# A change to a kernel

A Trainium2 kernel in raw Bass. Each change is traced through the code before it is run; then its result is given, and at the end why.

## The inputs

The reference program's inputs, by name, type and shape:

~~~text
r_dense_t: float32 [512, 256]
ids: int32 [512, 26]
tbl_0: float32 [1000, 64]
tbl_1: float32 [125000, 64]
tbl_2: float32 [1000, 64]
tbl_3: float32 [12500, 64]
tbl_4: float32 [12500, 64]
tbl_5: float32 [12500, 64]
tbl_6: float32 [1000, 64]
tbl_7: float32 [12500, 64]
tbl_8: float32 [1000, 64]
tbl_9: float32 [1250, 64]
tbl_10: float32 [125000, 64]
tbl_11: float32 [1250, 64]
tbl_12: float32 [1250, 64]
tbl_13: float32 [1000, 64]
tbl_14: float32 [1000, 64]
tbl_15: float32 [1250, 64]
tbl_16: float32 [1000, 64]
tbl_17: float32 [1250, 64]
tbl_18: float32 [125000, 64]
tbl_19: float32 [1000, 64]
tbl_20: float32 [1250, 64]
tbl_21: float32 [1000, 64]
tbl_22: float32 [12500, 64]
tbl_23: float32 [1000, 64]
tbl_24: float32 [1000, 64]
tbl_25: float32 [1000, 64]
W_top1: float32 [768, 512]
b_top1: float32 [512]
W_top2: float32 [512, 256]
b_top2: float32 [256]
W_top3: float32 [256, 1]
L0_rec_Wd: float32 [128, 256]
L0_rec_gd: float32 [128]
L0_rec_bd: float32 [128]
L0_rec_Ws: float32 [128, 64]
L0_rec_gs: float32 [128]
L0_rec_bs: float32 [128]
L0_rec_Wsi: float32 [32, 26]
L0_rec_gsi: float32 [32]
L0_rec_bsi: float32 [32]
L0_rec_Wl: float32 [512, 528]
L0_rec_gl: float32 [512]
L0_rec_bl: float32 [512]
~~~

## The kernel

This version passes the check below. Parts that the changes do not touch are left out, as marked.

~~~python
from contextlib import ExitStack
import numpy as np
import concourse.bass as bass
from concourse import mybir
ALU = mybir.AluOpType
ACT = mybir.ActivationFunctionType
AX = mybir.AxisListType
F32 = mybir.dt.float32
I32 = mybir.dt.int32
P = 128
VOCAB = [1000, 125000, 1000, 12500, 12500, 12500, 1000, 12500, 1000, 1250, 125000, 1250, 1250, 1000,
         1000, 1250, 1000, 1250, 125000, 1000, 1250, 1000, 12500, 1000, 1000, 1000]
NF = len(VOCAB)
D = 64
EW = 128
PR = 32
B = 512
CHUNKS = B // P
HALF = P // 2
TILES = HALF * NF // P
QUARTERS = 4
QB = HALF // QUARTERS
SLOTS = CHUNKS * QUARTERS
SPAN = 6
MAXD = 512
USED = 384
DENSE = 256
H1 = 512
H2 = 256
BANDS = 4
BAND = PR // BANDS
MOMENTS = PR + 2
KU = USED // P
KD = DENSE // P
EPS = 1e-5
def pair_pieces():
    pieces, at = [], 0
    for band in (0, 1, 3, 2):
        pair, end = BAND * BAND * band, PR * BAND
        while pair < end:
            number = min(end - pair, P - at % P)
            pieces.append((at // P, at % P, band, pair, number))
            at, pair = at + number, pair + number
    assert at % P == 0
    return pieces
PIECES = pair_pieces()
KZ = PIECES[-1][0] + 1
MOVES = 16 * (len(PIECES) + 1)
LAST_BY_SP = [piece for piece in PIECES if piece[0] % 2 == 0]
LAST_BY_ACT = [piece for piece in PIECES if piece[0] % 2 == 1]
def first_sample(t):
    return P * t // NF
def tiles_of(q):
    end = [-(-(q1 + 1) * QB * NF // P) for q1 in range(QUARTERS)]
    begin = end[q - 1] if q else 0
    return begin, end[q] - begin
def mix_parts(q):
    parts = []
    for t in range(TILES):
        lo = max(q * QB, first_sample(t))
        hi = min((q + 1) * QB, (P * (t + 1) - 1) // NF + 1)
        if lo < hi:
            parts.append((t, lo - first_sample(t), lo - q * QB, hi - lo))
    return parts
PACK = {}
# ... lines 66 to 69 left out
PACKED = max(end for _, end in PACK.values())
PAIR_PACK = {}
# ... lines 72 to 75 left out
PAIR_COLUMNS = max(end for _, end in PAIR_PACK.values())
def tower(nc, table, ids, offs, small, row_w, owner, dense_t, wd_t, pairs, wl, w1, w2, z_dram, s_dram, out):
    with ExitStack() as ctx:
        def sb(name, shape, dt=F32):
            return ctx.enter_context(nc.sbuf_tensor(name, shape, dt))
        def psum(name, shape):
            return ctx.enter_context(nc.psum_tensor(name, shape, F32))
        def sem(name):
            return ctx.enter_context(nc.semaphore(name))
        turn_ps = psum("turn_ps", [P, 512])
        quad_ps = psum("quad_ps", [P, 512])
        mix_ps = psum("mix_ps", [P, 512])
        dots_ps = psum("dots_ps", [P, 512])
        proj_ps = psum("proj_ps", [P, 2, 512])
        o_ps = psum("o_ps", [P, 512])
        o_turn_ps = psum("o_turn_ps", [P, 512])
        dense_ps = [o_ps[:], o_turn_ps[:], o_ps[:], o_turn_ps[:]]
        x_ps = dots_ps
        xsum_ps = dots_ps
        moment_ps = o_ps[0:MOMENTS, :]
        h1_ps = [quad_ps[:], mix_ps[:], turn_ps[:], proj_ps[:, 0, :]]
        h2_ps = [dots_ps[:], proj_ps[:, 1, :]]
        h2_last_ps = o_turn_ps
        h1_early_ps = o_turn_ps
        y_ps = dots_ps[0:1, P * (CHUNKS - 1):P * CHUNKS]
        y_early_ps = turn_ps[0:1, :]
        ids_sb = sb("ids_sb", [P, CHUNKS * TILES * 2], I32)
        offs_sb = sb("offs_sb", [P, CHUNKS * TILES * 2], I32)
        rows_sb = sb("rows_sb", [P, CHUNKS * TILES * 2], I32)
        e_rows = sb("e_rows", [P, CHUNKS, TILES, 2 * D])
        e_unit = sb("e_unit", [P, TILES, 2 * D])
        e_cols = sb("e_cols", [P, 2, 4 * P])
        e_prod = sb("e_prod", [P, 4 * 2, D])
        var_n = sb("var_n", [P, 8])
        std_n = sb("std_n", [P, 8])
# ... lines 111 to 118 left out
        moments = sb("moments", [MOMENTS, CHUNKS, 4, PR])
        z_pairs = sb("z_pairs", [P, KZ, 4, PR])
        moment_cols = sb("moment_cols", [MOMENTS, P])
        z_last = sb("z_last", [P, KZ, 4, PR])
        moment_last = sb("moment_last", [MOMENTS, P])
        small_sb = sb("small_sb", [P, PACKED])
# ... lines 125 to 169 left out
        h1_dense = sb("h1_dense", [P, H1 // P, B])
# ... lines 171 to 182 left out
        mixed, f_ready, projected, sq_ready, ssq_ready, stdp_ready = (
            sem(n) for n in ("mixed", "f_ready", "projected", "sq_ready", "ssq_ready", "stdp_ready"))
        y_ready, x_placed, dotted, z_saved, z_moved = (
            sem(n) for n in ("y_ready", "x_placed", "dotted", "z_saved", "z_moved"))
# ... lines 187 to 198 left out
        h1_done, h1_ready, h2_done, h2_ready, top_done, y_done = (
            sem(n) for n in ("h1_done", "h1_ready", "h2_done", "h2_ready", "top_done", "y_done"))
        early_done, early_added, top_early_done, y_early_done = (
            sem(n) for n in ("early_done", "early_added", "top_early_done", "y_early_done"))
        block = ctx.enter_context(nc.Block())
        def place(s):
            return s // QUARTERS, s % QUARTERS
        def wait(eng, semaphore, count):
            if not isinstance(count, int) or count > 0:
                eng.wait_ge(semaphore, count)
        def is_last(chunk):
            return isinstance(chunk, int) and chunk == CHUNKS - 1
        def o_turned_to(chunk, j):
            if is_last(chunk) and j == KU - 1:
                return h1_ps[H1 // P - 1][:, 0:P]
            return o_turn_ps[:, P * j:P * (j + 1)]
        def read_piece(eng, chunk, pairs_on_rows, piece, semaphore):
            t, row, band, pair, number = piece
            eng.dma_start(pairs_on_rows[row:row + number, t, :, :],
                          z_dram[chunk, band, :, :].rearrange("(k p) (c g) -> (p c) k g", k=4, g=PR)[pair:pair + number, :, :]
                          ).then_inc(semaphore, 16)
        def read_moments(eng, chunk, semaphore):
            eng.dma_start(moments[0:PR, chunk, :, :], s_dram[chunk, :, :].rearrange("(k p) g -> p k g", k=4)
                          ).then_inc(semaphore, 16)
        @block.sync
        def _(sp):
# ... lines 225 to 240 left out
            def write_z(chunk):
                sp.wait_ge(z_saved, chunk * QUARTERS + QUARTERS)
                mine = z_mine[:, bass.ds(chunk, 1), :, :]
                sp.dma_start(z_dram[bass.ds(chunk, 1), :, :, :].rearrange("s b p n -> p (s b) n"),
                             mine[:, :, 1:PR + 1, :].rearrange("p s (b c) g -> p (s b) (c g)", b=BANDS)).then_inc(z_out, 16)
                sp.dma_start(s_dram[bass.ds(chunk, 1), :, :].rearrange("s p g -> p (s g)"),
                             mine[:, :, 0, :].rearrange("p s g -> p (s g)")).then_inc(z_out, 16)
                sp.wait_ge(z_out, chunk * 32 + 32)
            def read_z(chunk):
                for piece in PIECES:
                    read_piece(sp, chunk, z_pairs, piece, z_moved)
                read_moments(sp, chunk, z_moved)
# ... lines 253 to 259 left out
            last = CHUNKS - 1
            sp.wait_ge(z_saved, SLOTS)
            sp.dma_start(z_dram[last, :, :, :].rearrange("b p n -> p b n"),
                         z_mine[:, last, 1:PR + 1, :].rearrange("p (b c) g -> p b (c g)", b=BANDS)).then_inc(z_last_out, 16)
# ... lines 264 to 267 left out
            read_moments(sp, last, s_last_in)
            sp.wait_ge(y_early_done, 1)
            sp.wait_ge(y_done, 1)
            sp.dma_start(out, y_out[:]).then_inc(out_done, 16)
            sp.wait_ge(out_done, 16)
        @block.gpsimd
        def _(pool):
            pool.memset(ones[:], 1.0).then_inc(consts, 1)
            pool.memset(eps[:], EPS).then_inc(consts, 1)
            pool.memset(gram[:], 0.0).then_inc(consts, 1)
            pool.memset(proj_w[:], 0.0).then_inc(consts, 1)
            pool.memset(feats[:, :, :, 0], 1.0).then_inc(consts, 1)
            pool.wait_ge(rows_ready, 1)
            def after_round(i):
                if i >= 1:
                    pool.wait_ge(dotted, i)
                elif i == 0:
                    pool.wait_ge(mixed, 1)
            for chunk in range(CHUNKS):
                for q in range(QUARTERS):
                    after_round(chunk * QUARTERS + q - 2)
                    t0, nt = tiles_of(q)
                    for t in range(t0, t0 + nt):
                        for ab in range(2):
                            col = (chunk * TILES + t) * 2 + ab
                            pool.indirect_dma_start(
                                out=e_rows[:, chunk, t, D * ab:D * (ab + 1)], out_offset=None, in_=table,
                                in_offset=bass.IndirectOffsetOnAxis(ap=rows_sb[:, col:col + 1], axis=0),
                            ).then_inc(gathered[chunk][q], 16)
        @block.tensor
        def _(pe):
# ... lines 299 to 301 left out
            pe.matmul(quad_ps[:, 0:PR], ones[0:NF, :], wsi_c[:], start=True, stop=True).then_inc(prep_pe, 1)
            pe.transpose(turn_ps[:, 0:D], ws_c[:], eye_sb[0:D, 0:D]).then_inc(prep_pe, 1)
            pe.wait_ge(prep_act, 2)
            pe.matmul(mix_ps[:, 0:D], ws_rows[:].rearrange("p a d -> p (a d)"), ws_rows[:, 0, :], start=True,
# ... lines 306 to 313 left out
            def top_dense(j):
                if j >= 2:
                    pe.wait_ge(dense_saved, j - 1)
                for c in range(KD):
                    mm = pe.matmul(dense_ps[j], w1_sb[:, KU + c, P * j:P * (j + 1)], dense_sb[:, c, :],
                                   start=(c == 0), stop=(c == KD - 1))
                mm.then_inc(dense_done, 1)
            pe.wait_ge(w1_dense_in, 16)
            top_dense(0)
            pe.wait_ge(prep_act, 6)
            pe.matmul(proj_ps[:, 1, :], ones[:], x_sq[:], start=True, stop=True).then_inc(prep_pe, 1)
            def sum_x():
                pe.wait_ge(x_ready, 1)
                pe.matmul(xsum_ps[:], ones[:], x_sb[:], start=True, stop=True).then_inc(xsum_done, 1)
            def weigh_moments(first, number):
                pe.wait_ge(wl_in, 16 * 3)
                pe.wait_ge(pick_ready, 1)
                pe.wait_ge(dense_saved, H1 // P)
                for c in range(first, first + number):
                    mm = pe.matmul(moment_ps, pick[:, c, :], wl_sb[:, c, :], start=(c == 0), stop=(c == KZ - 1))
                if first + number == KZ:
                    mm.then_inc(moment_done, 1)
            def turn(s):
                chunk, q = place(s)
                t0, nt = tiles_of(q)
                pe.wait_ge(gathered[chunk][q], 32 * nt)
                wait(pe, cols_ready, s)
                for t in range(nt):
                    mm = pe.transpose(turn_ps[:, P * t:P * (t + 1)], e_rows[:, chunk, t0 + t, :], eye_sb)
                mm.then_inc(turned, 1)
            def mix(s):
                _, q = place(s)
                pe.wait_ge(unit_ready, s + 1)
                wait(pe, f_ready, 2 * s)
                for n, (t, lo, at, number) in enumerate(mix_parts(q)):
                    mm = pe.matmul(mix_ps[:, PR * at:PR * (at + number)], e_unit[:, t, :],
                                   mixw_sb[:, t, lo:lo + number, :].rearrange("k b p -> k (b p)"),
                                   start=(n == 0), stop=(n == len(mix_parts(q)) - 1), skip_group_check=True)
                mm.then_inc(mixed, 1)
            def quad(s):
                _, q = place(s)
                _, nt = tiles_of(q)
                pe.wait_ge(cols_ready, s + 1)
                wait(pe, var_ready, s)
                for t in range(nt):
                    mm = pe.matmul(quad_ps[:, P * t:P * (t + 1)], e_cols[:, q % 2, P * t:P * (t + 1)], gram[:],
                                   start=True, stop=True)
                mm.then_inc(quad_done, 1)
            def dots(s):
                _, q = place(s)
                if s == 0:
                    pe.wait_ge(xsum_saved, 1)
                pe.wait_ge(y_ready, 2 * s + 2)
                pe.wait_ge(x_placed, s + 1)
                wait(pe, z_saved, s)
                for g in range(2 * QB // 4):
                    for k in range(4):
                        f = feats[:, q % 2, 4 * g + k, :]
                        mm = pe.matmul(dots_ps[PR * k:PR * (k + 1), (PR + 1) * g:(PR + 1) * (g + 1)], f[:, 2:PR + 2],
                                       f[:, 0:PR + 1], start=True, stop=True)
                mm.then_inc(dotted, 1)
            def project(s, ab):
                _, q = place(s)
                wait(pe, y_ready, 2 * s - 1 + ab)
                pe.wait_ge(f_ready, 2 * s + ab + 1)
                pe.matmul(proj_ps[:, ab, :], proj_w[:], f_sb[:, q % 2, ab, :], start=True,
                          stop=True).then_inc(projected, 1)
            def linear(chunk, part=range(KZ + 1)):
                pe.wait_ge(wl_ready, KZ)
                pe.wait_ge(moment_ready, 1)
                wait(pe, o_scaled, chunk)
                if not is_last(chunk):
                    pe.wait_ge(z_moved, chunk * MOVES + MOVES)
                pairs_on_rows, moments_on_rows = (z_last, moment_last) if is_last(chunk) else (z_pairs, moment_cols)
                for c in part:
                    if is_last(chunk) and c < KZ:
                        pe.wait_ge(z_last_in[c], 16 * sum(piece[0] == c for piece in PIECES))
                    if c < KZ:
                        pe.matmul(o_ps[:], pairs_on_rows[:, c, :, :].rearrange("p k g -> p (k g)"), wl_sb[:, c, :],
                                  start=(c == 0), stop=False)
                    else:
                        pe.wait_ge(moments_ready, chunk + 1)
                        pe.matmul(o_ps[:], moments_on_rows[:], moment_w[:], start=False, stop=True).then_inc(o_done, 1)
            def turn_o(chunk):
                pe.wait_ge(o_scaled, chunk + 1)
                wait(pe, o_saved, chunk)
                if chunk == 1:
                    pe.wait_ge(early_added, 2)
                if chunk == 2:
                    pe.wait_ge(early_added, 3)
                if is_last(chunk):
                    pe.wait_ge(h1_summed, H1 // P)
                for j in range(KU):
                    mm = pe.transpose(o_turned_to(chunk, j), o_unit[:, P * j:P * (j + 1)], eye_sb)
                mm.then_inc(o_turned, 1)
            def top_1(j, first, number):
                for c in range(KU):
                    mm = pe.matmul(h1_ps[j][:, P * first:P * (first + number)], w1_sb[:, c, P * j:P * (j + 1)],
                                   o_sb[:, c, P * first:P * (first + number)], start=(c == 0), stop=(c == KU - 1))
                return mm
            def top_early(chunk, j):
                pe.wait_ge(w1_in, 16)
                pe.wait_ge(o_saved, chunk + 1)
                for c in range(KU):
                    mm = pe.matmul(h1_early_ps[:, P * j:P * (j + 1)], w1_sb[:, c, P * j:P * (j + 1)],
                                   o_sb[:, c, P * chunk:P * (chunk + 1)], start=(c == 0), stop=(c == KU - 1))
                return mm
            for i in range(SLOTS - 1):
                turn(i)
                if i >= 1:
                    project(i - 1, 0)
                quad(i)
                if i >= 1:
                    project(i - 1, 1)
                if i in (6, 10, 14):
                    linear(i // 4 - 1, range(0, 2))
                if i in (7, 11):
                    linear(i // 4 - 1, range(3, 5))
                if i in (8, 12):
                    turn_o(i // 4 - 2)
                if i in (9, 13):
                    top_early(i // 4 - 2, 0)
                    top_early(i // 4 - 2, 1)
                mix(i)
                if i == 1:
                    sum_x()
                if i < 3:
                    top_dense(i + 1)
                if i == 3:
                    weigh_moments(0, 3)
                if i == 4:
                    weigh_moments(3, KZ - 3)
                if i in (6, 10, 14):
                    linear(i // 4 - 1, range(2, 3))
                if i in (7, 11):
                    linear(i // 4 - 1, range(5, KZ + 1))
                if i in (9, 13):
                    top_early(i // 4 - 2, 2).then_inc(early_done, 1)
                if i == 10:
                    top_early(0, 3).then_inc(early_done, 1)
                if i == SLOTS - 2:
                    project(i, 0)
                    project(i, 1)
                if i >= 1:
                    dots(i - 1)
            last = SLOTS - 1
            turn(last)
            linear(CHUNKS - 2, range(3, 4))
            quad(last)
            linear(CHUNKS - 2, range(4, KZ + 1))
            dots(last - 1)
            mix(last)
            project(last, 0)
            project(last, 1)
            pe.wait_ge(w1_in, 16)
            pe.wait_ge(var_ready, SLOTS)
            pe.wait_ge(cols_ready, SLOTS)
            turn_o(CHUNKS - 2)
            pe.wait_ge(o_saved, CHUNKS - 1)
            pe.wait_ge(f_ready, 2 * SLOTS)
            for j in range(2):
                top_1(j, CHUNKS - 2, 1).then_inc(h1_done, 1)
            dots(last)
            top_1(2, CHUNKS - 2, 1).then_inc(h1_done, 1)
            top_1(3, 1, CHUNKS - 2).then_inc(h1_done, 1)
            def top_2(first, number, turn, part=range(H1 // P)):
                for c in part:
                    pe.wait_ge(h1_ready, H1 // P * turn + c + 1)
                    for j in range(H2 // P):
                        to = (h2_last_ps[:, P * j:P * (j + 1)] if turn else h2_ps[j][:, P * first:P * (first + number)])
                        mm = pe.matmul(to, w2_sb[:, c, P * j:P * (j + 1)],
                                       h1_sb[:, c, P * first:P * (first + number)],
                                       start=(c == 0 and not (turn and j)),
                                       stop=(c == H1 // P - 1), skip_group_check=True)
                        if c == H1 // P - 1:
                            mm.then_inc(h2_done, 1)
            def top_3(first, number, turn):
                pe.wait_ge(h2_ready, H2 // P * (turn + 1))
                for c in range(H2 // P):
                    mm = pe.matmul(y_ps if turn else y_early_ps[:, P * first:P * (first + number)], w3_sb[:, c:c + 1],
                                   h2_sb[:, c, P * first:P * (first + number)], start=(c == 0), stop=(c == H2 // P - 1))
                return mm
            pe.wait_ge(w2_in, 16)
            pe.wait_ge(z_saved, SLOTS)
            top_2(0, CHUNKS - 1, 0)
            linear(CHUNKS - 1)
            top_3(0, CHUNKS - 1, 0).then_inc(top_early_done, 1)
            turn_o(CHUNKS - 1)
            pe.wait_ge(o_saved, CHUNKS)
            pe.wait_ge(o_saved_dve, 1)
            for j in range(H1 // P):
                if j == 2:
                    pe.wait_ge(y_early_done, 1)
                top_1(j, CHUNKS - 1, 1).then_inc(h1_done, 1)
            top_2(CHUNKS - 1, 1, 1)
            top_3(CHUNKS - 1, 1, 1).then_inc(top_done, 1)
        @block.scalar
        def _(act):
            act.wait_ge(consts, 5)
            act.activation(x_std[:, 0:1], eps[:, 0:1], ACT.Sqrt)
            act.wait_ge(small_in, 16)
            act.wait_ge(prep_pe, 1)
            for half in range(2):
                for ab in range(2):
# ... lines 518 to 520 left out
            act.wait_ge(prep_pe, 2)
            act.copy(ws_rows[:], turn_ps[:, 0:D].unsqueeze(1).to_broadcast([P, 2, D])).then_inc(prep_act, 1)
            act.activation(ws_grows[:], turn_ps[:, 0:D], ACT.Copy, scale=gs_sb[:, 0:1]).then_inc(prep_act, 1)
            act.wait_ge(prep_pe, 3)
            act.copy(gram[0:D, 0:D], mix_ps[0:D, 0:D])
# ... lines 526 to 531 left out
            act.wait_ge(prep_pe, 6)
            act.activation(x_std[:], proj_ps[:, 1, :], ACT.Sqrt, bias=eps[:, 0:1], scale=1.0 / EW).then_inc(prep_act, 1)
            def save_dense(j):
                act.wait_ge(dense_done, j + 1)
                act.copy(h1_dense[:, j, :], dense_ps[j]).then_inc(dense_saved, 1)
            save_dense(0)
            def square(s, ab):
                wait(act, ssq_ready, 2 * (s - 1) + ab + 1)
                act.wait_ge(projected, 2 * s + ab + 1)
                act.activation(y_sq[:, QB * ab:QB * (ab + 1), :].rearrange("p b q -> p (b q)"),
                               proj_ps[:, ab, :], ACT.Square).then_inc(sq_ready, 1)
            def save_cols(s):
                _, q = place(s)
                _, nt = tiles_of(q)
                act.wait_ge(turned, s + 1)
                wait(act, quad_done, s - 1)
                act.copy(e_cols[:, q % 2, 0:P * nt], turn_ps[:, 0:P * nt]).then_inc(cols_ready, 1)
            def save_f(s):
                _, q = place(s)
                act.wait_ge(mixed, s + 1)
                wait(act, projected, 2 * s - 2)
                for ab in range(2):
                    act.copy(f_sb[0:D, q % 2, ab, :], mix_ps[D * ab:D * (ab + 1), :]).then_inc(f_ready, 1)
            def root_n(s):
                act.wait_ge(var_ready, s + 1)
                act.activation(std_n[:], var_n[:], ACT.Sqrt, bias=eps[:, 0:1], scale=1.0 / EW).then_inc(std_ready, 1)
            def root_p(s):
                act.wait_ge(ssq_ready, 2 * s + 2)
                act.activation(std_p[:], var_p[:], ACT.Sqrt, bias=eps[:, 0:1], scale=1.0 / PR).then_inc(stdp_ready, 1)
            def place_x(s):
                chunk, q = place(s)
                act.wait_ge(x_ready, 1)
                wait(act, dotted, s - 1)
                x = x_sb[:].rearrange("p (s k q a i) -> p s k q a i", s=CHUNKS, k=4, q=QUARTERS, a=2)
                for ab in range(2):
                    src = x[:, bass.ds(chunk, 1), :, q, ab, :].rearrange("p s k i -> p (s i) k")
                    last = act.copy(feats[:, q % 2, QB * ab:QB * (ab + 1), 1].rearrange("p (i k) -> p i k", k=4), src)
                last.then_inc(x_placed, 1)
            def save_z(s):
                chunk, q = place(s)
                act.wait_ge(dotted, s + 1)
                n = 2 * QB // 4
                act.copy(z_mine[:, bass.ds(chunk, 1), :, n * q:n * (q + 1)].rearrange("p s c g -> p (s c) g"),
                         dots_ps[:, 0:(PR + 1) * n].rearrange("p (g c) -> p c g", c=PR + 1)).then_inc(z_saved, 1)
            def save_xsum():
                act.wait_ge(xsum_done, 1)
                act.copy(moments[PR:PR + 1, :, :, :].rearrange("p s k g -> p (s k g)"),
                         xsum_ps[PR:PR + 1, :]).then_inc(xsum_saved, 1)
            def save_moment_w():
                act.wait_ge(moment_done, 1)
                act.activation(moment_w[:], moment_ps, ACT.Copy, scale=gsi_m[0:MOMENTS, :]).then_inc(moment_saved, 1)
            def gain_wl(first, number):
                act.wait_ge(wl_mean_ready, 1)
                act.wait_ge(moment_done, 1)
                for c in range(first, first + number):
                    act.activation(wl_sb[:, c, :], wl_sb[:, c, :], ACT.Identity, bias=wl_bias[:, c:c + 1],
                                   scale=wl_gain[:, c:c + 1]).then_inc(wl_ready, 1)
            def take_moments(chunk):
                if is_last(chunk):
                    act.wait_ge(s_last_in, 16)
                else:
                    act.wait_ge(z_moved, chunk * MOVES + MOVES)
                    wait(act, o_done, chunk)
                act.copy((moment_last if is_last(chunk) else moment_cols)[:],
                         moments[:, chunk, :, :].rearrange("p k g -> p (k g)")).then_inc(moments_ready, 1)
            def square_o(chunk):
                act.wait_ge(o_done, chunk + 1)
                act.activation(o_sq[:], o_ps[:], ACT.Square, accum_out=o_var[:]).then_inc(osq_done, 1)
            def root_o(chunk):
                act.wait_ge(osq_done, chunk + 1)
                act.activation(o_std[:], o_var[:], ACT.Sqrt, bias=eps[:, 0:1], scale=1.0 / MAXD).then_inc(ostd_done, 1)
            def scale_o(chunk):
                act.wait_ge(orstd_done, chunk + 1)
                act.activation(o_unit[:], o_ps[:, 0:USED], ACT.Copy, scale=o_rstd[:, 0:1]).then_inc(o_scaled, 1)
            def save_o(chunk):
                act.wait_ge(o_turned, chunk + 1)
                for j in range(KU - 1 if is_last(chunk) else KU):
                    last_copy = act.activation(o_sb[:, j, P * chunk:P * (chunk + 1)], o_turned_to(chunk, j),
                                               ACT.Identity, bias=bl_sb[:, j:j + 1], scale=gl_sb[:, j:j + 1])
                last_copy.then_inc(o_saved, 1)
            def end_round(i):
                square(i, 1)
                place_x(i)
                root_p(i)
            for i in range(SLOTS - 1):
                save_cols(i)
                if i >= 1:
                    square(i - 1, 0)
                root_n(i)
                if i >= 1:
                    end_round(i - 1)
                save_f(i)
                if i == 1:
                    save_xsum()
                if i < 3:
                    save_dense(i + 1)
                if i == 4:
                    save_moment_w()
                if i == 5:
                    gain_wl(0, KZ)
                if i in (6, 10, 14):
                    take_moments((i - 6) // 4)
                if i in (7, 11):
                    square_o(i // 4 - 1)
                    root_o(i // 4 - 1)
                    scale_o(i // 4 - 1)
                if i in (8, 12):
                    save_o(i // 4 - 2)
                if i == SLOTS - 2:
                    square(i, 0)
                    end_round(i)
                if i >= 1:
                    save_z(i - 1)
            last = SLOTS - 1
            save_cols(last)
            root_n(last)
            place_x(last)
            square_o(CHUNKS - 2)
            root_o(CHUNKS - 2)
            save_f(last)
            save_z(last - 1)
            square(last, 0)
            square(last, 1)
            root_p(last)
            save_o(CHUNKS - 2)
            save_z(last)
            act.wait_ge(z_saved, SLOTS)
            act.dma_start(s_dram[CHUNKS - 1, :, :], z_mine[:, CHUNKS - 1, 0, :]).then_inc(s_last_out, 16)
            def relu_1(j, first, number, turn):
                act.wait_ge(early_added, 3)
                act.wait_ge(h1_summed, H1 // P * turn + j + 1)
                at = slice(P * first, P * (first + number))
                act.activation(h1_sb[:, j, at], h1_dense[:, j, at], ACT.Relu,
                               bias=b1_sb[:, j:j + 1]).then_inc(h1_ready, 1)
            def relu_2(j, first, number, turn):
                act.wait_ge(h2_done, H2 // P * 2 if turn else j + 1)
                at = slice(P * first, P * (first + number))
                act.activation(h2_sb[:, j, at], h2_last_ps[:, P * j:P * (j + 1)] if turn else h2_ps[j][:, at], ACT.Relu,
                               bias=b2_sb[:, j:j + 1]).then_inc(h2_ready, 1)
            for j in range(3):
                relu_1(j, 0, CHUNKS - 1, 0)
            act.wait_ge(z_last_out, 16)
            for piece in LAST_BY_ACT:
                read_piece(act, CHUNKS - 1, z_last, piece, z_last_in[piece[0]])
            relu_1(3, 0, CHUNKS - 1, 0)
            relu_2(0, 0, CHUNKS - 1, 0)
            take_moments(CHUNKS - 1)
            square_o(CHUNKS - 1)
            root_o(CHUNKS - 1)
            scale_o(CHUNKS - 1)
            save_o(CHUNKS - 1)
            for j in range(H1 // P):
                relu_1(j, CHUNKS - 1, 1, 1)
            for j in range(H2 // P):
                relu_2(j, CHUNKS - 1, 1, 1)
            act.wait_ge(top_done, 1)
            act.copy(y_out[:, P * (CHUNKS - 1):B], y_ps).then_inc(y_done, 1)
        @block.vector
        def _(dve):
            links = [0]
            def link(instruction):
                links[0] += 1
                instruction.then_inc(chain, 1)
                dve.wait_ge(chain, links[0])
            def centre(out, in_, mean, width):
                link(dve.tensor_reduce(mean, in_, AX.X, ALU.add))
                link(dve.tensor_scalar(mean, mean, 1.0 / width, None, ALU.mult))
                return dve.tensor_tensor(out, in_, mean.unsqueeze(2).to_broadcast(list(in_.shape)), ALU.subtract)
            dve.wait_ge(ids_in, 32)
            dve.tensor_tensor(rows_sb[:], ids_sb[:], offs_sb[:], ALU.add).then_inc(rows_ready, 1)
            dve.wait_ge(small_in, 16)
            centre(ws_c[:].unsqueeze(1), ws_sb[0:D, :].unsqueeze(1), ws_mean[:], EW).then_inc(prep_dve, 1)
# ... lines 704 to 715 left out
            def norm_x():
                dve.wait_ge(prep_act, 7)
                link(dve.reciprocal(x_rstd[:], x_std[:]))
                link(dve.tensor_tensor(x_unit[:], x_ps[:], x_rstd[:], ALU.mult))
                dve.tensor_scalar(x_sb[:], x_unit[:], gd_sb[:, 0:1], bd_sb[:, 0:1], ALU.mult,
                                  ALU.add).then_inc(x_ready, 1)
            def variance_p(s, ab):
                wait(dve, stdp_ready, s)
                dve.wait_ge(sq_ready, 2 * s + ab + 1)
                dve.tensor_reduce(var_p[:, QB * ab:QB * (ab + 1)], y_sq[:, QB * ab:QB * (ab + 1), :], AX.X,
                                  ALU.add).then_inc(ssq_ready, 1)
            def variance_n(s):
                chunk, q = place(s)
                t0, nt = tiles_of(q)
                dve.wait_ge(quad_done, s + 1)
                wait(dve, std_ready, s)
                dve.wait_ge(gathered[chunk][q], 32 * nt)
                dve.tensor_tensor(e_prod[:, 0:2 * nt, :].rearrange("p a d -> p (a d)"), quad_ps[:, 0:P * nt],
                                  e_rows[:, chunk, t0:t0 + nt, :].rearrange("p t d -> p (t d)"), ALU.mult).then_inc(prod_done, 1)
                dve.wait_ge(prod_done, s + 1)
                dve.tensor_reduce(var_n[:, 0:2 * nt], e_prod[:, 0:2 * nt, :], AX.X, ALU.add).then_inc(var_ready, 1)
            def invert_p(s):
                dve.wait_ge(stdp_ready, s + 1)
                dve.reciprocal(rstd_p[:], std_p[:]).then_inc(rstdp_done, 1)
            def norm_p(s):
                _, q = place(s)
                wide = [P, QB, PR]
                dve.wait_ge(rstdp_done, s + 1)
                wait(dve, dotted, s - 1)
                for ab in range(2):
                    dve.tensor_tensor(feats[:, q % 2, QB * ab:QB * (ab + 1), 2:PR + 2],
                                      proj_ps[:, ab, :].rearrange("p (b q) -> p b q", q=PR),
                                      rstd_p[:, QB * ab:QB * (ab + 1)].unsqueeze(2).to_broadcast(wide),
                                      ALU.mult).then_inc(y_ready, 1)
            def norm_n(s):
                chunk, q = place(s)
                t0, nt = tiles_of(q)
                dve.wait_ge(std_ready, s + 1)
                dve.reciprocal(rstd_n[:], std_n[:]).then_inc(rstdn_done, 1)
                dve.wait_ge(rstdn_done, s + 1)
                wait(dve, mixed, s - QUARTERS + 1 + (q < QUARTERS - 1))
                dve.tensor_tensor(e_unit[:, t0:t0 + nt, :].rearrange("p t (a d) -> p (t a) d", d=D),
                                  e_rows[:, chunk, t0:t0 + nt, :].rearrange("p t (a d) -> p (t a) d", d=D),
                                  rstd_n[:, 0:2 * nt].unsqueeze(2).to_broadcast([P, 2 * nt, D]),
                                  ALU.mult).then_inc(unit_ready, 1)
            def mean_wl(first, number):
                dve.wait_ge(wl_in, 16 * 3)
                dve.tensor_reduce(wl_mean[:, first:first + number], wl_sb[:, first:first + number, :], AX.X,
                                  ALU.add).then_inc(wl_summed, 1)
                if first + number == KZ:
                    dve.wait_ge(wl_summed, 2)
                    link(dve.tensor_scalar(wl_mean[:], wl_mean[:], -1.0 / MAXD, None, ALU.mult))
                    dve.tensor_tensor(wl_bias[:], wl_mean[:], wl_gain[:], ALU.mult).then_inc(wl_mean_ready, 1)
            def choose_moments():
                dve.wait_ge(pairs_in, 16)
                shape = [P, KZ, MOMENTS]
                link(dve.tensor_tensor(pick_p[:], is_p.rearrange("p (k m) -> p k m", m=MOMENTS),
                                       bsi_c.unsqueeze(2).to_broadcast(shape), ALU.mult))
                link(dve.tensor_tensor(pick_c[:], is_c.rearrange("p (k m) -> p k m", m=MOMENTS),
                                       bsi_p.unsqueeze(2).to_broadcast(shape), ALU.mult))
                link(dve.tensor_tensor(pick[:], pick_p[:], pick_c[:], ALU.add))
                link(dve.tensor_tensor(one_w[:], bsi_p, bsi_c, ALU.mult))
                dve.tensor_scalar(pick[:, :, MOMENTS - 1], one_w[:], float(EW), None, ALU.mult).then_inc(pick_ready, 1)
                link(dve.tensor_tensor(wl_gain[:], gsi_p, gsi_c, ALU.mult))
            def centre_moment_w():
                dve.wait_ge(moment_saved, 1)
                link(dve.tensor_reduce(moment_mean[:], moment_w[:], AX.X, ALU.add))
                link(dve.tensor_scalar(moment_mean[:], moment_mean[:], 1.0 / MAXD, None, ALU.mult))
                dve.tensor_scalar(moment_w[:], moment_w[:], moment_mean[:, 0:1], None,
                                  ALU.subtract).then_inc(moment_ready, 1)
            def invert_o(chunk):
                dve.wait_ge(ostd_done, chunk + 1)
                dve.reciprocal(o_rstd[:], o_std[:]).then_inc(orstd_done, 1)
            def save_o(chunk):
                j = KU - 1
                dve.wait_ge(o_turned, chunk + 1)
                dve.tensor_scalar(o_sb[:, j, P * chunk:P * (chunk + 1)], o_turned_to(chunk, j),
                                  gl_sb[:, j:j + 1], bl_sb[:, j:j + 1], ALU.mult, ALU.add).then_inc(o_saved_dve, 1)
            def scale_o(chunk):
                dve.wait_ge(orstd_done, chunk + 1)
                dve.tensor_scalar(o_unit[:], o_ps[:, 0:USED], o_rstd[:, 0:1], None, ALU.mult).then_inc(o_scaled, 1)
            def relu_2(j, first, number):
                dve.wait_ge(h2_done, j + 1)
                at = slice(P * first, P * (first + number))
                dve.tensor_scalar(h2_sb[:, j, at], h2_ps[j][:, at], b2_sb[:, j:j + 1], 0.0, ALU.add,
                                  ALU.max).then_inc(h2_ready, 1)
            early = [0]
            def add_early(chunk, j, number):
                early[0] += 1
                dve.wait_ge(early_done, early[0])
                at = slice(P * chunk, P * (chunk + 1))
                dve.tensor_tensor(h1_dense[:, j:j + number, at],
                                  h1_early_ps[:, P * j:P * (j + number)].rearrange("p (j b) -> p j b", b=P),
                                  h1_dense[:, j:j + number, at], ALU.add).then_inc(early_added, 1)
            for i in range(SLOTS):
                variance_n(i)
                if 1 <= i < SLOTS - 1:
                    variance_p(i - 1, 0)
                norm_n(i)
                if 1 <= i < SLOTS - 1:
                    variance_p(i - 1, 1)
                    invert_p(i - 1)
                    norm_p(i - 1)
                if i == SLOTS - 2:
                    variance_p(i, 0)
                    variance_p(i, 1)
                    invert_p(i)
                    norm_p(i)
                if i == 0:
                    norm_x()
                if i in (7, 11):
                    invert_o(i // 4 - 1)
                if i in (9, 13):
                    add_early(i // 4 - 2, 0, 3)
                if i == 10:
                    add_early(0, 3, 1)
                if i == 1:
                    choose_moments()
                if i == 3:
                    mean_wl(0, 3)
                if i == 4:
                    mean_wl(3, KZ - 3)
                if i == 5:
                    centre_moment_w()
            last = SLOTS - 1
            invert_o(CHUNKS - 2)
            scale_o(CHUNKS - 2)
            variance_p(last, 0)
            variance_p(last, 1)
            invert_p(last)
            norm_p(last)
            def add_dense(first, number, turn):
                for j in range(H1 // P):
                    dve.wait_ge(h1_done, H1 // P * turn + j + 1)
                    at = slice(P * (first if turn or j < 3 else 1), P * (first + number))
                    dve.tensor_tensor(h1_dense[:, j, at], h1_ps[j][:, at], h1_dense[:, j, at],
                                      ALU.add).then_inc(h1_summed, 1)
            add_dense(CHUNKS - 2, 1, 0)
            relu_2(1, 0, CHUNKS - 1)
            invert_o(CHUNKS - 1)
            save_o(CHUNKS - 1)
            dve.wait_ge(top_early_done, 1)
            dve.tensor_copy(y_out[:, 0:P * (CHUNKS - 1)], y_early_ps[:, 0:P * (CHUNKS - 1)]).then_inc(y_early_done, 1)
            add_dense(CHUNKS - 1, 1, 1)
def kernel(**inputs):
    import concourse.bacc as bacc
    from concourse.bass_utils import run_bass_kernel_spmd
    a = {k: np.asarray(v) for k, v in inputs.items()}
    def by_partition(m):
        return np.ascontiguousarray(m.reshape(-1, P, m.shape[1]).transpose(1, 0, 2))
    def columns(v):
        return np.ascontiguousarray(v.reshape(-1, P).T)
    order = np.arange(B).reshape(CHUNKS, 2, QUARTERS, QB // 4, 4).transpose(0, 4, 2, 1, 3).reshape(-1)
    small = np.zeros((P, PACKED), np.float32)
    def put(name, v):
        begin, end = PACK[name]
        small[:v.shape[0], begin:end] = v
# ... lines 873 to 889 left out
    first = np.array([first_sample(t) for t in range(TILES)])[:, None]
    owner = ((sample - first)[:, :, None] == np.arange(SPAN)).astype(np.float32).transpose(1, 0, 2)
    p_of, c_of = np.zeros((P, KZ), int), np.zeros((P, KZ), int)
    for t, row, band, pair, number in PIECES:
# ... lines 894 to 924 left out
    args = [nc.dram_tensor(f"{name}_dram", v.shape, mybir.dt.from_np(v.dtype), kind="ExternalInput").ap()
            for name, v in arrays.items()]
    args.append(nc.dram_tensor("z_dram", (CHUNKS, BANDS, P, BAND * PR), F32).ap())
    args.append(nc.dram_tensor("s_dram", (CHUNKS, P, PR), F32).ap())
    args.append(nc.dram_tensor("out_dram", (1, B), F32, kind="ExternalOutput").ap())
# ... lines 930 to 935 left out
~~~

## The check

Each version is built for the chip and then run in the instruction-level simulator with its race detector on. The run must end, and the outputs must be finite and agree with the reference within bounds. A version can fail by a data race, a semaphore race, a deadlock, NaN or inf, wrong values, a read of memory that it has not written, or a refusal by the build. The simulator fills memory that was never written with NaN and refuses most reads of bytes that still belong to an earlier tile.

## Change 1, to the kernel above

~~~diff
--- before.py
+++ after.py
@@ -279,10 +279,10 @@
             pool.memset(feats[:, :, :, 0], 1.0).then_inc(consts, 1)
             pool.wait_ge(rows_ready, 1)
             def after_round(i):
-                if i >= 1:
-                    pool.wait_ge(dotted, i)
-                elif i == 0:
-                    pool.wait_ge(mixed, 1)
+                if i >= 2:
+                    pool.wait_ge(dotted, i - 1)
+                elif i >= 0:
+                    pool.wait_ge(mixed, i + 1)
             for chunk in range(CHUNKS):
                 for q in range(QUARTERS):
                     after_round(chunk * QUARTERS + q - 2)
@@ -397,10 +397,8 @@
             def turn_o(chunk):
                 pe.wait_ge(o_scaled, chunk + 1)
                 wait(pe, o_saved, chunk)
-                if chunk == 1:
-                    pe.wait_ge(early_added, 2)
-                if chunk == 2:
-                    pe.wait_ge(early_added, 3)
+                if chunk in (1, 2):
+                    pe.wait_ge(early_added, chunk)
                 if is_last(chunk):
                     pe.wait_ge(h1_summed, H1 // P)
                 for j in range(KU):
@@ -425,13 +423,13 @@
                 quad(i)
                 if i >= 1:
                     project(i - 1, 1)
-                if i in (6, 10, 14):
-                    linear(i // 4 - 1, range(0, 2))
                 if i in (7, 11):
-                    linear(i // 4 - 1, range(3, 5))
+                    linear(i // 4 - 1, range(0, 1))
                 if i in (8, 12):
+                    linear(i // 4 - 2, range(3, 4))
+                if i in (9, 13):
                     turn_o(i // 4 - 2)
-                if i in (9, 13):
+                if i in (10, 14):
                     top_early(i // 4 - 2, 0)
                     top_early(i // 4 - 2, 1)
                 mix(i)
@@ -443,39 +441,40 @@
                     weigh_moments(0, 3)
                 if i == 4:
                     weigh_moments(3, KZ - 3)
-                if i in (6, 10, 14):
-                    linear(i // 4 - 1, range(2, 3))
                 if i in (7, 11):
-                    linear(i // 4 - 1, range(5, KZ + 1))
-                if i in (9, 13):
-                    top_early(i // 4 - 2, 2).then_inc(early_done, 1)
+                    linear(i // 4 - 1, range(1, 3))
+                if i in (8, 12):
+                    linear(i // 4 - 2, range(4, KZ + 1))
                 if i == 10:
+                    top_early(0, 2)
                     top_early(0, 3).then_inc(early_done, 1)
-                if i == SLOTS - 2:
-                    project(i, 0)
-                    project(i, 1)
-                if i >= 1:
-                    dots(i - 1)
+                if i >= 2:
+                    dots(i - 2)
             last = SLOTS - 1
+            project(last - 1, 0)
+            dots(last - 2)
+            project(last - 1, 1)
             turn(last)
+            linear(CHUNKS - 2, range(0, 1))
+            quad(last)
+            linear(CHUNKS - 2, range(1, 3))
+            mix(last)
             linear(CHUNKS - 2, range(3, 4))
-            quad(last)
-            linear(CHUNKS - 2, range(4, KZ + 1))
-            dots(last - 1)
-            mix(last)
             project(last, 0)
             project(last, 1)
+            dots(last - 1)
+            linear(CHUNKS - 2, range(4, KZ + 1))
+            top_early(1, 2)
+            top_early(1, 3).then_inc(early_done, 1)
+            dots(last)
+            turn_o(CHUNKS - 2)
             pe.wait_ge(w1_in, 16)
             pe.wait_ge(var_ready, SLOTS)
             pe.wait_ge(cols_ready, SLOTS)
-            turn_o(CHUNKS - 2)
+            pe.wait_ge(f_ready, 2 * SLOTS)
             pe.wait_ge(o_saved, CHUNKS - 1)
-            pe.wait_ge(f_ready, 2 * SLOTS)
-            for j in range(2):
+            for j in range(H1 // P):
                 top_1(j, CHUNKS - 2, 1).then_inc(h1_done, 1)
-            dots(last)
-            top_1(2, CHUNKS - 2, 1).then_inc(h1_done, 1)
-            top_1(3, 1, CHUNKS - 2).then_inc(h1_done, 1)
             def top_2(first, number, turn, part=range(H1 // P)):
                 for c in part:
                     pe.wait_ge(h1_ready, H1 // P * turn + c + 1)
@@ -495,8 +494,9 @@
                 return mm
             pe.wait_ge(w2_in, 16)
             pe.wait_ge(z_saved, SLOTS)
-            top_2(0, CHUNKS - 1, 0)
+            top_2(0, CHUNKS - 1, 0, range(0, 2))
             linear(CHUNKS - 1)
+            top_2(0, CHUNKS - 1, 0, range(2, 4))
             top_3(0, CHUNKS - 1, 0).then_inc(top_early_done, 1)
             turn_o(CHUNKS - 1)
             pe.wait_ge(o_saved, CHUNKS)
@@ -629,36 +629,39 @@
                     save_moment_w()
                 if i == 5:
                     gain_wl(0, KZ)
-                if i in (6, 10, 14):
-                    take_moments((i - 6) // 4)
                 if i in (7, 11):
-                    square_o(i // 4 - 1)
-                    root_o(i // 4 - 1)
-                    scale_o(i // 4 - 1)
+                    take_moments(i // 4 - 1)
                 if i in (8, 12):
+                    square_o(i // 4 - 2)
+                    root_o(i // 4 - 2)
+                    scale_o(i // 4 - 2)
+                if i in (9, 13):
                     save_o(i // 4 - 2)
-                if i == SLOTS - 2:
-                    square(i, 0)
-                    end_round(i)
-                if i >= 1:
-                    save_z(i - 1)
+                if i >= 2:
+                    save_z(i - 2)
             last = SLOTS - 1
+            square(last - 1, 0)
+            save_z(last - 2)
+            square(last - 1, 1)
+            place_x(last - 1)
+            root_p(last - 1)
             save_cols(last)
             root_n(last)
+            take_moments(CHUNKS - 2)
+            save_f(last)
             place_x(last)
+            square(last, 0)
+            square(last, 1)
+            save_z(last - 1)
+            root_p(last)
             square_o(CHUNKS - 2)
             root_o(CHUNKS - 2)
-            save_f(last)
-            save_z(last - 1)
-            square(last, 0)
-            square(last, 1)
-            root_p(last)
-            save_o(CHUNKS - 2)
             save_z(last)
             act.wait_ge(z_saved, SLOTS)
             act.dma_start(s_dram[CHUNKS - 1, :, :], z_mine[:, CHUNKS - 1, 0, :]).then_inc(s_last_out, 16)
+            save_o(CHUNKS - 2)
             def relu_1(j, first, number, turn):
-                act.wait_ge(early_added, 3)
+                act.wait_ge(early_added, 2)
                 act.wait_ge(h1_summed, H1 // P * turn + j + 1)
                 at = slice(P * first, P * (first + number))
                 act.activation(h1_sb[:, j, at], h1_dense[:, j, at], ACT.Relu,
@@ -668,18 +671,19 @@
                 at = slice(P * first, P * (first + number))
                 act.activation(h2_sb[:, j, at], h2_last_ps[:, P * j:P * (j + 1)] if turn else h2_ps[j][:, at], ACT.Relu,
                                bias=b2_sb[:, j:j + 1]).then_inc(h2_ready, 1)
-            for j in range(3):
+            for j in range(2):
                 relu_1(j, 0, CHUNKS - 1, 0)
             act.wait_ge(z_last_out, 16)
             for piece in LAST_BY_ACT:
                 read_piece(act, CHUNKS - 1, z_last, piece, z_last_in[piece[0]])
-            relu_1(3, 0, CHUNKS - 1, 0)
-            relu_2(0, 0, CHUNKS - 1, 0)
+            for j in range(2, 4):
+                relu_1(j, 0, CHUNKS - 1, 0)
             take_moments(CHUNKS - 1)
             square_o(CHUNKS - 1)
             root_o(CHUNKS - 1)
             scale_o(CHUNKS - 1)
             save_o(CHUNKS - 1)
+            relu_2(0, 0, CHUNKS - 1, 0)
             for j in range(H1 // P):
                 relu_1(j, CHUNKS - 1, 1, 1)
             for j in range(H2 // P):
@@ -799,36 +803,25 @@
                 at = slice(P * first, P * (first + number))
                 dve.tensor_scalar(h2_sb[:, j, at], h2_ps[j][:, at], b2_sb[:, j:j + 1], 0.0, ALU.add,
                                   ALU.max).then_inc(h2_ready, 1)
-            early = [0]
-            def add_early(chunk, j, number):
-                early[0] += 1
-                dve.wait_ge(early_done, early[0])
+            def add_early(chunk):
+                dve.wait_ge(early_done, chunk + 1)
                 at = slice(P * chunk, P * (chunk + 1))
-                dve.tensor_tensor(h1_dense[:, j:j + number, at],
-                                  h1_early_ps[:, P * j:P * (j + number)].rearrange("p (j b) -> p j b", b=P),
-                                  h1_dense[:, j:j + number, at], ALU.add).then_inc(early_added, 1)
+                dve.tensor_tensor(h1_dense[:, :, at], h1_early_ps[:].rearrange("p (j b) -> p j b", b=P),
+                                  h1_dense[:, :, at], ALU.add).then_inc(early_added, 1)
             for i in range(SLOTS):
                 variance_n(i)
-                if 1 <= i < SLOTS - 1:
+                norm_n(i)
+                if i >= 1:
                     variance_p(i - 1, 0)
-                norm_n(i)
-                if 1 <= i < SLOTS - 1:
                     variance_p(i - 1, 1)
                     invert_p(i - 1)
                     norm_p(i - 1)
-                if i == SLOTS - 2:
-                    variance_p(i, 0)
-                    variance_p(i, 1)
-                    invert_p(i)
-                    norm_p(i)
                 if i == 0:
                     norm_x()
-                if i in (7, 11):
-                    invert_o(i // 4 - 1)
-                if i in (9, 13):
-                    add_early(i // 4 - 2, 0, 3)
+                if i in (8, 12):
+                    invert_o(i // 4 - 2)
                 if i == 10:
-                    add_early(0, 3, 1)
+                    add_early(0)
                 if i == 1:
                     choose_moments()
                 if i == 3:
@@ -838,22 +831,23 @@
                 if i == 5:
                     centre_moment_w()
             last = SLOTS - 1
-            invert_o(CHUNKS - 2)
-            scale_o(CHUNKS - 2)
             variance_p(last, 0)
             variance_p(last, 1)
             invert_p(last)
             norm_p(last)
+            invert_o(CHUNKS - 2)
+            scale_o(CHUNKS - 2)
+            add_early(1)
             def add_dense(first, number, turn):
                 for j in range(H1 // P):
                     dve.wait_ge(h1_done, H1 // P * turn + j + 1)
-                    at = slice(P * (first if turn or j < 3 else 1), P * (first + number))
+                    at = slice(P * first, P * (first + number))
                     dve.tensor_tensor(h1_dense[:, j, at], h1_ps[j][:, at], h1_dense[:, j, at],
                                       ALU.add).then_inc(h1_summed, 1)
             add_dense(CHUNKS - 2, 1, 0)
-            relu_2(1, 0, CHUNKS - 1)
             invert_o(CHUNKS - 1)
             save_o(CHUNKS - 1)
+            relu_2(1, 0, CHUNKS - 1)
             dve.wait_ge(top_early_done, 1)
             dve.tensor_copy(y_out[:, 0:P * (CHUNKS - 1)], y_early_ps[:, 0:P * (CHUNKS - 1)]).then_inc(y_early_done, 1)
             add_dense(CHUNKS - 1, 1, 1)
~~~

### Trace

1. The diff, in order.
 - gpsimd `after_round`: thresholds on `dotted` and `mixed`.
 - `turn_o`: `early_added` counts become `chunk`.
 - PE loop: `linear`, `turn_o` and most of `top_early` one round later; `dots(i - 1)` becomes `dots(i - 2)` (`o_ps`, `o_turn_ps`, `dots_ps`, `feats`).
 - PE tail: `project(last - 1, ...)`, `dots(last - 2)` before `turn(last)`; the rest reordered; four `top_1` for one chunk; `top_2` split.
 - ACT loop: `take_moments`, `square_o`, `save_o` later; `save_z(i - 2)`.
 - ACT tail: `square(last - 1, ...)`, `save_z(last - 2)`, `place_x(last - 1)`, `root_p(last - 1)` before `save_cols(last)`; `relu_1` waits `early_added` 2; relu calls moved.
 - DVE: one `add_early` per chunk; `norm_n(i)` before both `variance_p(i - 1, ...)`, which now run for every i >= 1; the `i == SLOTS - 2` block removed; tail reordered and `add_dense` narrowed.

2. Gathers. Slot s calls `after_round(s - 2)`. s=2 waits `mixed` 1, s=3 `mixed` 2, s=4 `dotted` 1, s=15 `dotted` 12. `dots(0)` runs in PE round 2, which needs gathers only up to slot 2; `dots(11)` runs in round 13. No threshold depends on its own slot. Each gather writes its own `e_rows[:, chunk, t, ...]`, so looser throttling overwrites nothing.

3. Is `feats[:, q % 2]` overwritten early now that dots lag by two? `place_x(s)` and `norm_p(s)` both do `wait(..., dotted, s - 1)`, meaning `dots(s - 2)` finished. In round 9, `norm_p(8)` and `place_x(8)` wait for `dotted` 7, that is `dots(6)`, issued in PE round 8. The buffer is guarded and the increment comes from an earlier round. `dots(s)` waits `z_saved` s, so `dots_ps` is drained first; `dots(0)` in round 2 waits `xsum_saved`, set in ACT round 1.

4. `linear`. `pair_pieces` gives 256+192+64+128 = 640 pairs, so KZ is 5. Chunk 0 runs c=0 and 1..2 in round 7, then 3 and 4..5 in round 8: each part once, start at 0, stop at 5. Chunk 1 uses rounds 11 and 12; chunk 2 uses (0), (1,2), (3), (4,5) in the tail. `z_moved` for chunk 0 needs `z_saved` 4, set by `save_z(3)` in ACT round 5. Lines 253 to 259 of the sync queue are left out, so their own waits cannot be checked. `square_o(0)` in ACT round 8 waits `o_done` 1 from PE round 8, whose `moments_ready` came in ACT round 7.

5. `o_turn_ps`. Chunk 0: `turn_o` in round 9, `save_o` in ACT round 9, `top_early(0, 0..3)` in round 10 after `o_saved` 1. Four groups in one bank each finish before the next starts; the Trainium skill's PSUM page says a start clears bits and not data, so finished columns survive. `early_done` 1 sits on the last matmul, and matmuls complete in program order. `turn_o(1)` in round 13 waits `early_added` 1. Chunk 1: halves in round 14 and the tail, `early_done` 2, then `turn_o(2)` waits `early_added` 2. The counts agree.

6. DVE loop, middle round i=9: `variance_n(9)`, `norm_n(9)`, `variance_p(8, 0)`, `variance_p(8, 1)`, `invert_p(8)`, `norm_p(8)`. ACT round 9: `save_cols(9)`, `square(8, 0)`, `root_n(9)`, `square(8, 1)`, `place_x(8)`, `root_p(8)`. `variance_n(9)` needs `quad(9)`, which needs `save_cols(9)`, first in the ACT round. `norm_n(9)` needs `root_n(9)`, which precedes `root_p(8)`. `root_p(8)` waits `ssq_ready` 18, given by `variance_p(8, 1)`. This round closes, because ACT places `save_cols` and `root_n` ahead of `root_p`.

7. The handover to the tail. After the loop ACT issues, in order: `square(14, 0)`, `save_z(13)`, `square(14, 1)`, `place_x(14)`, `root_p(14)`, `save_cols(15)`, `root_n(15)`. DVE still has loop round i=15: `variance_n(15)`, `norm_n(15)`, then `variance_p(14, 0)`, `variance_p(14, 1)`. Does anything supply the count for `root_p(14)` in time?
 - `root_p(14)`: `act.wait_ge(ssq_ready, 2 * s + 2)` = 30.
 - `ssq_ready` is incremented only in `variance_p`. DVE rounds 1 to 14 cover s=0..13, giving 28. The removed `i == SLOTS - 2` block was what ran `variance_p(14, ...)` in round 14.
 - The remaining two come after `variance_n(15)`, which does `dve.wait_ge(quad_done, s + 1)` = 16.
 - The sixteenth `quad_done` is from `quad(15)`, which does `pe.wait_ge(cols_ready, s + 1)` = 16.
 - The sixteenth `cols_ready` is from `save_cols(15)`, behind `root_p(14)` on ACT.

8. Can any link be bypassed? The wait in `root_p` is a plain `wait_ge` on ACT's own stream, so later ACT instructions do not pass it. `variance_n(15)` likewise stands before `variance_p(14, 0)` on DVE. ACT does reach the wait: `project(14, 0)`, `dots(13)` and `project(14, 1)` precede `turn(15)` on PE, and need only `f_ready` 30, `y_ready` 28, `x_placed` 14 and `z_saved` 13, all from rounds up to 14. So `projected` reaches 30, `dotted` 14, and ACT arrives at `root_p(14)` with `ssq_ready` at 28. PE goes through `turn(15)` and perhaps `linear(2, range(0, 1))`, then stands at `quad(15)` with `cols_ready` at 15. The cycle ACT → DVE → PE → ACT is independent of timing.

9. Remaining places, briefly. `o_unit` and `o_rstd` for chunk 2 on DVE follow `ostd_done` 3, issued after ACT's `save_o(1)`. Late `top_1` and `top_2` lie beyond the cycle and cannot be met. `h1_dense` for chunks 0 and 1 now gets all four j from `add_early`, matching the narrower `add_dense` range.

10. Weighing. The rounds up to 14 show ordered reuse of `feats`, `dots_ps`, `o_ps` and `o_turn_ps`, so no race is expected earlier. The wait cycle at `root_p(14)` is certain on every schedule: ACT waits for `ssq_ready` 30 with only 28 available. The forecast is a deadlock.

Verdict before the run: it deadlocks (chance of passing: 2 in 100).

### Result

The version deadlocked.

~~~text
DeadlockException: Deadlock detected!
simulate(): machine quiescent with 6 timeline(s) still parked — deadlock:
  Core 0: ACT waits for DVE, DVE waits for PE, PE waits for ACT.
  Core 0: ACT is stuck at I-2016 (Activation, kernel.py:560): ssq_ready (Sem141) is 28 and must be >= 30. DVE I-2511 (TensorReduce, kernel.py:729) would add 1, but comes 7 instructions after I-2500, where DVE is stuck; 3 more instructions would add to it.
  Core 0: DVE is stuck at I-2500 (EventSemaphore, just before kernel.py:737): quad_done (Sem133) is 15 and must be >= 16. PE I-1413 (Matmult, kernel.py:359) would add 1, but comes 3 instructions after I-1410, where PE is stuck.
  Core 0: PE is stuck at I-1410 (EventSemaphore, just before kernel.py:359): cols_ready (Sem132) is 15 and must be >= 16. ACT I-2019 (TensorCopy, kernel.py:548) would add 1, but comes 2 instructions after I-2016, where ACT is stuck.
  Core 0: PL is stuck at I-2577 (EventSemaphore, just after kernel.py:293): barrier_Pool_Activation_PE_DVE_SP_gather (Sem96) is 0 and must be >= 4. ACT I-2568 (Drain, just after kernel.py:692) would add 1, but comes 55 instructions after I-2016, where ACT is stuck; 3 more instructions would add to it.
  Core 0: SP is stuck at I-108 (DMACopy, kernel.py:262): z_saved (Sem146) is 14 and must be >= 16. ACT I-2040 (TensorCopy, kernel.py:574) would add 1, but comes 16 instructions after I-2016, where ACT is stuck; 1 more instruction would add to it.
~~~

## Trying a fix

Step 7 found it: ACT's `ssq_ready` 28 against 30, DVE's `quad_done` 15 and PE's `cols_ready` 15 close there. `root_p(14)` must follow `root_n(15)`. A like cycle: `top_3` awaits `h2_ready` 2 before `turn_o(3)`, but both `relu_2` follow `save_o(3)`, which awaits `o_turned` 4.

~~~diff
--- before.py
+++ after.py
@@ -498,6 +498,6 @@
             linear(CHUNKS - 1)
             top_2(0, CHUNKS - 1, 0, range(2, 4))
+            turn_o(CHUNKS - 1)
             top_3(0, CHUNKS - 1, 0).then_inc(top_early_done, 1)
-            turn_o(CHUNKS - 1)
             pe.wait_ge(o_saved, CHUNKS)
             pe.wait_ge(o_saved_dve, 1)
@@ -645,7 +645,7 @@
             square(last - 1, 1)
             place_x(last - 1)
-            root_p(last - 1)
             save_cols(last)
             root_n(last)
+            root_p(last - 1)
             take_moments(CHUNKS - 2)
             save_f(last)
~~~

`save_cols(15)` now releases `quad(15)`, `variance_n(15)` and then `variance_p(14, ...)`, so `ssq_ready` reaches 30. `turn_o(3)` releases both `save_o(3)` calls before PE waits for `h2_ready` 2. The moved `top_3` writes `turn_ps`, whereas `turn_o(3)` uses `o_turn_ps` and `proj_ps`, and the `y_early_done` wait still protects `turn_ps`. All counts stay. The left-out sync waits and a race in the reordered tail are the remaining risks; a pass is likely. Chance of passing: 87 in 100.

The patched version passed the check.

The run confirms both moves together; neither was tested alone, and the patched version was not run on a chip. The patch cures both wait cycles. It gives up the change's place for `root_p(14)` ahead of `save_cols(15)`, and `top_3` for the early chunks ahead of `turn_o(3)`. The cause's "`root_p(14)` must follow `root_n(15)`" holds only while DVE keeps `variance_n(15)` and `norm_n(15)` ahead of `variance_p(14, ...)`.

## Why change 1 failed

An instruction behind a blocked wait cannot satisfy it; this follows from the code and from the strict FIFO that the Trainium skill gives for ScalarE and VectorE. Before the change, the `i == SLOTS - 2` blocks ran `root_p(14)` on ACT ahead of `save_cols(15)`, and `variance_p(14, ...)` on DVE ahead of `variance_n(15)`.

Moving `save_cols(last)` up alone is not enough with the DVE order kept (not run): `norm_n(15)` would still need `std_ready` 16 from `root_n(15)`.

The second cycle breaks the same rule across PE, ACT and DVE. It is read from the code: the run stopped at the first cycle, so no message shows it. Before the change, `relu_2(0, 0, CHUNKS - 1, 0)` and `relu_2(1, 0, CHUNKS - 1)` came ahead of the last chunk's `save_o` on their engines, so `top_3` could stand ahead of `turn_o`. With both calls kept behind `save_o`, as the change has them, `top_3` has to move behind `turn_o` as well.

A chip would hang too: the skill names unsatisfiable semaphore waits as a cause.

The trace in hindsight. The verdict was right. Step 7 decided it, and its counts are those of the message. Step 8's "perhaps `linear(2, range(0, 1))`" is settled: PE stood at the wait for `quad(15)`, past that call. This also settles step 4's doubt, which rested on left-out sync lines, as far as chunk 2's first `linear` part; the patched version's run to the end settles the rest. Step 9 set the late `top_1` and `top_2` aside as beyond the cycle and did not trace the waits around `top_3(0, CHUNKS - 1, 0)`, where the second cycle lay.

To carry over. When a change delays a stage by a round and reorders a loop's handover to its tail, count each semaphore at the handover and follow every wait through all the in-order engine streams. After one cycle is found, trace the tail's moved waits too, since a second cycle can hide behind the first.
